# A change to a kernel

A Trainium2 kernel in raw Bass. Each change is traced through the code before it is run; then its result is given, and at the end why.

## The inputs

From the reference program:

~~~python
kernel_name = 'mk_perceiver_d2_seqx_r4_c3dc92'
~~~

The reference program's inputs, by name, type and shape:

~~~text
x: float32 [1, 128, 512]
ctx_2048: float32 [1, 12544, 512]
itok_BxS_0_1023: int32 [1, 128]
L0_xattn_W_kvc: float32 [512, 128]
L0_xattn_W_dq: float32 [512, 192]
L0_xattn_W_uq: float32 [192, 2048]
L0_xattn_W_qr: float32 [192, 1024]
L0_xattn_W_uk: float32 [128, 2048]
L0_xattn_W_kr: float32 [128, 64]
L0_xattn_W_uv: float32 [128, 2048]
L0_xattn_W_o: float32 [2048, 512]
L0_attn_proj_w: float32 [512, 512]
L0_attn_proj_b: float32 [512]
L0_attn_qkv_w: float32 [1536, 512]
L0_attn_qkv_b: float32 [1536]
L0_attn_attn_out_w: float32 [512, 512]
L0_attn_attn_out_b: float32 [512]
L0_attn_ln_g: float32 [512]
L0_attn_ln_b: float32 [512]
L0_attn_in_proj_w: float32 [2048, 512]
L0_attn_conv_w: float32 [1024, 4]
L0_attn_conv_b: float32 [1024]
L0_attn_x_proj_w: float32 [160, 1024]
L0_attn_dt_proj_w: float32 [1024, 128]
L0_attn_dt_proj_b: float32 [1024]
L0_attn_A_log: float32 [1024, 16]
L0_attn_D: float32 [1024]
L0_attn_out_proj_w: float32 [512, 1024]
L0_ffn_w1: float32 [1408, 512]
L0_ffn_w2: float32 [1408, 512]
L0_ffn_w3: float32 [512, 1408]
L1_xattn_wq: float32 [512, 512]
L1_xattn_bq: float32 [512]
L1_xattn_wkv: float32 [1024, 512]
L1_xattn_bkv: float32 [1024]
L1_xattn_wp: float32 [512, 512]
L1_xattn_bp: float32 [512]
L1_attn_wq_a: float32 [512, 384]
L1_attn_q_a_ln_w: float32 [384]
L1_attn_wq_b: float32 [384, 3072]
L1_attn_wkv_a: float32 [512, 192]
L1_attn_kv_a_ln_w: float32 [128]
L1_attn_wkv_b: float32 [128, 4096]
L1_attn_wo: float32 [2048, 512]
L1_ffn_router_w: float32 [32, 512]
L1_ffn_e_bias: float32 [32]
L1_ffn_W_gate: float32 [32, 512, 256]
L1_ffn_W_up: float32 [32, 512, 256]
L1_ffn_W_down: float32 [32, 256, 512]
L1_ffn_shared_gate: float32 [512, 512]
L1_ffn_shared_up: float32 [512, 512]
L1_ffn_shared_down: float32 [512, 512]
~~~

## The kernel

This version passes the check below. Parts that the changes do not touch are left out, as marked.

~~~python
from contextlib import ExitStack
import numpy as np
import concourse.bass as bass
from concourse import mybir
ALU = mybir.AluOpType
ACT = mybir.ActivationFunctionType
F32 = mybir.dt.float32
I32 = mybir.dt.int32
U32 = mybir.dt.uint32
F32R = mybir.dt.float32r
BF16 = mybir.dt.bfloat16
F16 = mybir.dt.float16
AX = mybir.AxisListType.X
P = 128
D = 512
KC = D // P
H = 16
LK = 12544
WIN = 9
TB = 8
NB = P // TB
WK = WIN * TB
FF = 1408
FM = FF // P
DI = 1024
DC = DI // P
NS = 16
NE = 32
# ... lines 29 to 35 stand in the diff
TILES = [n // P for n in KEYS]
NT = LK // P
MAGIC = 12582912.0
NEG = 1.0e30
L0X_W = dict(dq=0, uq=1024, qb=3072, qr=5120, uk=8960, kr=11008, kvc=11136, uv=11648, wo=13696)
L0X_T = dict(g=21888, gT=26496, g2=31104, qn=32256, qr=34304, qa=36352,
             kcT=768, kcb=8320, kr=1920, krT=3072, krm=4864, vm=6016, vneg=7168,
# ... lines 43 to 49 stand in the diff
L1X_T = dict(wqT=8192, k=(0, 2048), v=(4096, 6144), kb=(8192, 10240), vb=(12288, 14336), p=(16384, 18432),
             oT=22528, sum=20480, qT=23808, mx=23040)
L1X_K = dict(h=(14336, 16384), l=(18432, 20480), qh=8192, ql=8704)
L1X_R = dict(kh=25344, kl=27392, vh=38528, vl=40576, ch=(29440, 31488), cl=(33536, 35584), mrow=24320, ones=24832,
             mh=24960)
FILL = dict(raw_v=40576, raw=(42624, 43136, 43648), h=(44160, 44672, 45184), l=(45696, 46208, 46720),
            out=(47232, 47744, 48256))
L1A_W = dict(qbn=25344, qbp=31488, qa=34560, kva=36096, kbk=37120, kbv=39168, wo=0)
L1A_T = dict(ql=23552, qlT=23936, ckv=24320, kT=24576, kpe=24960, kn=34560, mask=36608, qc=37120, qs=38144, qn=25344,
             p=29440, v=27392, pT=25344, o=29440, rows=47872, ropes=48384, ident=48640)
MOE_W = dict(su=39680, sg=37632, router=48384, eb=48512, sd=25344,
             ring=(8192, 11264, 14336, 17408, 20480, 41728, 44800, 31488, 34560, 0, 3072, 28416, 38656))
MOE_T = dict(xg=27392, big=48608, gw=6144, gwT=7168, sm=23552, g=23872, sgt=24032, eg=24544, hh=24800, hT=25056,
# ... lines 63 to 67 left out
GROUPS = 8
PER = 4
class Steps:
    def __init__(self, sem, names):
        names = " ".join(names).split()
        self.sem, self.names, self.n = sem, names, 0
        self.at = {name: i + 1 for i, name in enumerate(names)}
        assert len(self.at) == len(names)
    def done(self, name):
        assert self.names[self.n] == name, (self.names[self.n], name)
        self.n += 1
        return self.sem, 1
    def __getitem__(self, name):
# ... lines 81 to 94 stand in the diff
    "z6 gz6 rt6 sg6 xg6 gt6"]
# ... lines 96 to 102 stand in the diff
    "xn6 xT6 sel6 pick6 gw6 xg6 gt6 sg6 x6"]
def build(nc, A, out):
    with ExitStack() as st:
        def sb(name, shape, dt=F32):
            return st.enter_context(nc.sbuf_tensor(name, shape, dt))
        def sem(name):
            return st.enter_context(nc.semaphore(name))
        big = sb("big", [P, BIG])
        base = nc.sbuf_base - 4 * BIG
        def half_tensor(name, off, *shape):
            return nc.alloc_sbuf_tensor_at(name, [P, *shape], F32R, offset=base + 4 * off)
        r = L1X_R
        wk_h = half_tensor("wk_h", r["kh"], KC, D)
# ... lines 116 to 129 left out
        ident_r = half_tensor("ident_r", L1A_T["ident"], P)
        mask_r = half_tensor("mask_r", L1A_T["mask"], 4, P)
        xres = sb("xres", [P, D])
        xn = sb("xn", [P, D])
# ... lines 134 to 144 left out
        pk = st.enter_context(nc.psum_tensor("pk", [P, 8, 512], F32))
        ident = cst[:, 0:128]
        ropeT = cst[:, 128:256]
        before = cst[:, 256:384]
# ... lines 149 to 152 left out
        def R(off, *shape, rows=P):
            n = 1
            for s in shape:
                n *= s
            v = big[0:rows, off:off + n]
            if len(shape) == 1:
                return v
            names = "abcd"[:len(shape)]
            return v.rearrange(f"p ({' '.join(names)}) -> p {' '.join(names)}",
                               **dict(zip(names, shape)))
        rows0 = R(L0A_W["rows"], 4 * D)
        fill_raw = [R(o, KC, P) for o in FILL["raw"]]
        fill_out = [R(o, D) for o in FILL["out"]]
        ctx_raw = [R(o, 4, KC, P) for o in L1X_W["raw"]]
        k_new = [R(o, 4, KB) for o in L1X_T["k"]]
        v_new = [R(o, 4, D) for o in L1X_T["v"]]
        k_old = [R(o, 4, KB) for o in L1X_T["kb"]]
        v_old = [R(o, 4, D) for o in L1X_T["vb"]]
        p_T = [R(o, 4, 512) for o in L1X_T["p"]]
        p_sum = R(L1X_T["sum"], 4, 512)
# ... lines 173 to 178 stand in the diff
        dve_s = Steps(sem("dve_steps"), DVE_STEPS)
        dve_chain = sem("dve_chain")
        act_chain = sem("act_chain")
        var_ready = sem("var_ready")
        rstd_ready = sem("rstd_ready")
# ... lines 184 to 189 stand in the diff
        gate_up_in = [[sem(f"ld_gate_up_{part}{s}") for s in range(SLOTS)] for part in "ab"]
        down_in = [sem(f"ld_down{s}") for s in range(SLOTS)]
        stored = sem("stored")
        wv_upper = sem("wv_upper_written")
        wv_split = sem("wv_split")
        wk_upper = sem("wk_upper_written")
        wk_split = sem("wk_split")
        fill_loaded = [sem("fill_keys_loaded_a"), sem("fill_keys_loaded_b"), sem("fill_keys_loaded_c")]
        fill_upper = sem("fill_upper_written")
        fill_split = sem("fill_split")
        fill_done = sem("fill_projected")
        fill_copied = sem("fill_copied")
        fill_spilled = [sem("fill_spilled_a"), sem("fill_spilled_b"), sem("fill_spilled_c")]
# ... lines 203 to 220 left out
        def quanta(b):
            keys, values = [("k", b, g) for g in range(4)], values_of(b)
            if b == BLOCKS - 2:
                return keys
            if b == BLOCKS - 1:
                return keys + values_of(b - 1) + values
            return [x for pair in zip(keys, values) for x in pair] if values else keys
        first_q = [sum(len(quanta(c)) for c in range(b)) for b in range(BLOCKS)]
        PROJECTED = first_q[-1] + len(quanta(BLOCKS - 1))
        def fill_bank(i):
            if i < 7:
                return (7, 7, 7, 4, 5, 6, 7)[i]
            if i < FILL_ON_SP:
# ... lines 234 to 240 stand in the diff
            at = BLOCKS - 1 if what == "v" and b == BLOCKS - 2 else b
            return first_q[at] + quanta(at).index((what, b, g)) + 1
        first_t = [4 * b for b in range(BLOCKS)]
        gu_done = sem("gate_up_done")
        gu_half = sem("gate_up_first_half_done")
        eg_done = sem("expert_exp_done")
        h_done = sem("expert_h_done")
        hT_done = sem("expert_h_turned")
        hTc_done = sem("expert_hT_copied")
        dn_done = sem("expert_down_done")
        y_copied = sem("expert_y_copied")
        cb_done = sem("experts_combined")
# ... lines 253 to 259 left out
        def _(sp):
# ... lines 261 to 265 left out
            sp.dma_start(seg_i[:, 1:1 + P], A["seg"].broadcast_to([P, P])).then_inc(L["seg"], 16)
# ... lines 267 to 288 left out
            sp.wait_ge(*dve_s["sub0"])
            load(R(w["proj"], 2048), "proj", "l0a_a")
            load_parts(w["qkv"], 6144, "qkv", "l0a_a")
            load(R(w["ao"], 2048), "aow", "l0a_b")
            sp.wait_ge(*pe_s["PT0"])
            load_parts(w["inp"], 8192, "inp", "l0a_c")
            sp.wait_ge(*dve_s["x1"])
            sp.dma_start(R(w["rows"], 4 * D), A["rows0"].broadcast_to([P, 4 * D])).then_inc(L["rows0"], 16)
            load_parts(FFN_W["w1"], 5632, "w1", "w1")
            load_parts(FFN_W["w2"], 5632, "w2", "w2")
            sp.wait_ge(*pe_s["v1"])
            load_parts(FFN_W["w3"], 5632, "w3", "w3")
# ... lines 301 to 306 stand in the diff
            w = L1X_W
            for i in range(FILL_ON_SP, FILLED):
                if i + 5 < FILLED:
                    sp.wait_ge(fill_split, i + 3)
                    fill_load(i + 5)
# ... lines 312 to 319 stand in the diff
                    sp.wait_ge(*pe_s["x13"])
                    ctx_block(0)
                    ctx_block(1)
            for k in range(3):
                sp.wait_ge(fill_spilled[k], 16 * ((FILLED - k + 2) // 3))
            sp.dma_start(R(w["rows"], 1024), A["rows4"].broadcast_to([P, 1024])).then_inc(L["l1x_wp"], 16)
            load(R(w["wp"], 2048), "wp", "l1x_wp")
            def spill_keys(b):
                n = KEYS[b]
                sp.wait_ge(proj_copied, copied_after(b, "k", 3))
                sp.dma_start(k_spill[b, :, :, 0:n], k_new[b % 2][:, :, 0:n]).then_inc(k_spilled[b % 2], 16)
            def spill_values(b):
# ... lines 332 to 334 left out
            def fetch(b):
                n, nt = KEYS[b], TILES[b]
                if b < 2:
                    sp.wait_ge(s_done, 4 * BLOCKS)
                    sp.wait_ge(ctx_split, BLOCKS)
# ... lines 340 to 348 left out
            for b in range(BLOCKS):
                if b + 2 < BLOCKS:
# ... lines 351 to 353 left out
                if FILLED_BLOCKS <= b < BLOCKS - 2:
# ... lines 355 to 357 left out
            spill_values(BLOCKS - 2)
            spill_values(BLOCKS - 1)
# ... lines 360 to 365 left out
            for b in range(2, BLOCKS):
                fetch(b)
                if b == 3:
                    sp.wait_ge(*dve_s["xm4"])
                    sp.dma_start(R(L1A_T["rows"], D), A["rows5"].broadcast_to([P, D])).then_inc(L["l1a_k"], 16)
# ... lines 371 to 374 left out
                if b in (7, 9, 11, 13):
                    if b == 7:
                        sp.wait_ge(s_done, 4 * BLOCKS)
                        for odd in range(2):
                            sp.wait_ge(k_spilled[odd], 16 * ((BLOCKS + 1 - odd) // 2))
                            sp.wait_ge(v_spilled[odd], 16 * values_spilled_by(BLOCKS - 1 - (BLOCKS - 1 - odd) % 2))
# ... lines 381 to 403 left out
            sp.dma_start(R(w["eb"], NE), A["ebias"].broadcast_to([P, NE])).then_inc(L["router"], 16)
            sp.dma_start(R(MOE_T["msk"], 64), A["moec"].broadcast_to([P, 64])).then_inc(L["router"], 16)
# ... lines 406 to 432 left out
        def _(pool):
# ... lines 434 to 457 left out
            lows = iter(range(FILLED))
            def low_parts(until):
                for i in lows:
                    low_part(i)
                    if i == until:
                        break
# ... lines 464 to 467 left out
            low_parts(FILLED - 1)
# ... lines 469 to 480 left out
            for b in range(BLOCKS):
# ... lines 482 to 491 left out
            key_low_parts(BLOCKS - 1)
# ... lines 493 to 497 left out
        def _(pe):
            mm = nc.tensor.matmul
            def turn(dst, src, n=P):
                return nc.tensor.transpose(dst, src, ident[0:n, 0:n])
            def turn_x(k, bank, src=xn, name=None):
                pe.wait_ge(*dve_s[f"xn{k}"])
# ... lines 504 to 512 left out
                return m
            def project(bank, w, x, n, kcs, n0=0, start=True, stop=True):
                for c in range(kcs):
                    m = mm(pk[:, bank, 0:n], x[:, c, :], w[:, c, n0:n0 + n],
                           start=(start and c == 0), stop=(stop and c == kcs - 1),
                           skip_group_check=not (start and stop))
                return m
            def bank4(b, h, rows=P, n=P):
                return pk[0:rows, b + h // 4, (h % 4) * n:(h % 4 + 1) * n]
            stage = {"passes": 0}
            bank_used = {}
            def fill(n):
                for _ in range(n):
# ... lines 526 to 533 stand in the diff
                    x, a = ((fill_h, wv_h), (fill_h, wv_l), (fill_l, wv_h))[k % 3]
                    m = mm(pk[:, fill_bank(i), :], x[i % 3][:, k // 3, :], a[:, k // 3, :], start=(k == 0),
                           stop=(k == 3 * KC - 1), skip_group_check=True)
                    if k == 3 * KC - 1:
                        m.then_inc(fill_done, 1)
                    stage["passes"] += 1
            w, t = L0X_W, L0X_T
            pe.wait_ge(L["cst"], 16)
            turn_x(0, 0)
            pe.wait_ge(L["l0x_q"], 16)
            pe.wait_ge(*dve_s["xT0"])
            wdq = R(w["dq"], KC, 2 * P)
            for h in range(2):
# ... lines 547 to 556 left out
            for h in range(H):
                mm(bank4(2, h), wuq[:, h, :], qc[:, 0, :], start=(h % 4 == 0), stop=False, skip_group_check=True)
            for h in range(H):
                m = mm(bank4(2, h), wqb[0:64, h, :], qc[0:64, 1, :], start=False, stop=True, skip_group_check=True)
# ... lines 561 to 573 left out
            for h in range(H):
                m = mm(bank4(2, h), wuk[:, h, :], qn[:, h, :], start=True, stop=True)
# ... lines 576 to 600 left out
            fill(12)
# ... lines 602 to 606 left out
            fill(12)
# ... lines 608 to 612 left out
            for b in range(NB):
                m = turn(bank4(3, b, rows=WK), R(t["kcb"], NB, WK)[:, b, :])
            m.then_inc(*pe_s.done("kb"))
            fill(8)
# ... lines 617 to 625 left out
            fill(48)
            pe.wait_ge(*dve_s["P0"])
            pr = R(t["s"], NB, WK)
            for b in range(NB):
                m = turn(bank4(0, b, rows=WK), pr[:, b, :])
            m.then_inc(*pe_s.done("PT0"))
            fill(4)
            pe.wait_ge(*dve_s["PT0"])
            pe.wait_ge(*act_s["PT0"])
            pT, kb = R(t["pT"], NB, P, rows=WK), R(t["kb"], NB, P, rows=WK)
            pe.wait_ge(fill_copied, 6)
            for b in range(NB):
                if b == 12:
# ... lines 639 to 644 stand in the diff
            ocT, wuv = R(t["ocT"], H, P), R(w["uv"], H, P)
            for h in range(H):
                m = mm(bank4(0, h), wuv[:, h, :], ocT[:, h, :], start=True, stop=True)
            m.then_inc(*pe_s.done("oh0"))
            fill(8)
            pe.wait_ge(*dve_s["oh0"])
            pe.wait_ge(*act_s["oh0"])
            pe.wait_ge(L["l0x_o"], 16)
            project(4, R(w["wo"], H, D), R(t["ohT"], H, P), D, H).then_inc(*pe_s.done("y0"))
            w, t = L0A_W, L0A_T
            fill(16)
            turn_x(1, 0)
            fill(4)
            pe.wait_ge(*dve_s["xT1"])
            pe.wait_ge(L["l0a_a"], 64)
            project_T(1, R(w["proj"], KC, D), xT, 4, KC).then_inc(*pe_s.done("h1"))
            fill(4)
            pe.wait_ge(*dve_s["h1"])
            hT = R(t["hT"], KC, P)
# ... lines 664 to 669 stand in the diff
            weight_mean(0)
            pe.wait_ge(*dve_s["qk1"])
            qk = R(t["qkT"], 8, P)
            for h in range(8):
                r = 64 * (h % 2)
                m = mm(pk[:, h % 2, (h // 2) * P:(h // 2 + 1) * P], qk[r:r + 64, h // 2, :],
                       qk[r:r + 64, 4 + h // 2, :], start=True, stop=True)
            m.then_inc(*pe_s.done("S1"))
            fill(32)
            pe.wait_ge(*dve_s["P1"])
            pr = R(t["p"], 8, P)
            for h in range(8):
                m = turn(bank4(0, h), pr[:, h, :])
            m.then_inc(*pe_s.done("PT1"))
            fill(8)
            pe.wait_ge(*dve_s["PT1"])
            pT = R(t["pT"], 8, P)
            v = R(t["v"], D)
            for h in range(8):
                r = 64 * (h % 2)
                m = mm(pk[r:r + 64, 2, (h // 2) * P:(h // 2 + 1) * P], v[:, h * 64:(h + 1) * 64],
                       pT[:, (h % 2) * 4 + h // 2, :], start=True, stop=True)
            m.then_inc(*pe_s.done("c1"))
            fill(6)
# ... lines 694 to 701 stand in the diff
            pe.wait_ge(L["l0a_c"], 64)
            inp = R(w["inp"], KC, 2048)
            project_T(0, inp, xT, 8, KC).then_inc(*pe_s.done("u2"))
            weight_mean(2)
            project_T(2, inp, xT, 8, KC, m0=8).then_inc(*pe_s.done("z2"))
            fill(36)
            pe.wait_ge(*act_s["cs2"])
            pe.wait_ge(L["l0a_d"], 32)
            pe.wait_ge(*dve_s["gam2"])
            uc = R(t["uc"], DC, P)
            xp = R(w["xp"], DC, 160)
            for c in range(DC):
                m = mm(pk[:, 4, 0:P], xp[:, c, 0:P], uc[:, c, :], start=(c == 0), stop=(c == DC - 1))
            m.then_inc(*pe_s.done("dt2"))
            for c in range(DC):
                m = mm(pk[0:32, 5, 0:P], xp[:, c, P:160], uc[:, c, :], start=(c == 0), stop=(c == DC - 1))
            m.then_inc(*pe_s.done("bc2"))
            fill(6)
# ... lines 720 to 746 stand in the diff
            w, t = FFN_W, FFN_T
            fill(14)
            turn_x(3, 7)
            fill(2)
            pe.wait_ge(*dve_s["xT3"])
            pe.wait_ge(*act_s["wt0"])
            pe.wait_ge(fill_copied, FILLED - 2)
            project_T(0, R(w["w1"], KC, FF), xT, FM, KC).then_inc(*pe_s.done("x13"))
            pe.wait_ge(*act_s["wt1"])
            pe.wait_ge(fill_copied, FILLED - 1)
            project_T(3, R(w["w2"], KC, FF), xT, FM, KC).then_inc(*pe_s.done("x23"))
            fill(8)
            assert stage["passes"] == 3 * KC * FILLED
            pe.wait_ge(*dve_s["h3"])
            pe.wait_ge(*act_s["wt2"])
# ... lines 762 to 789 left out
            def scores(b, g):
                n = KEYS[b]
                if 4 * b + g == 0:
                    pe.wait_ge(*dve_s["q4s"])
                pe.wait_ge(key_split, 4 * b + g + 1)
                if 4 * b + g:
                    pe.wait_ge(max_done, 4 * b + g)
                for k, (q, x) in enumerate(((q_h, key_h), (q_l, key_h), (q_h, key_l))):
                    for j in range(4):
                        r = slice(32 * j, 32 * j + 32)
                        m = mm(pk[:, j, 0:n], q[r, g, :], x[b % 2][r, g, 0:n], start=(k == 0), stop=(k == 2),
                               skip_group_check=True)
                m.then_inc(s_done, 1)
# ... lines 803 to 830 left out
            def quantum(what, b, g):
                (project_keys if what == "k" else project_values)(b, g)
            pe.wait_ge(fill_copied, FILLED)
            pe.wait_ge(wk_split, 1)
            pe.wait_ge(ctx_split, 1)
            for what, c, g in quanta(0):
                if g == 3:
                    pe.wait_ge(*dve_s["x3"])
                quantum(what, c, g)
            pe.wait_ge(*dve_s["wqT4"])
            turn_x(4, 0)
            pe.wait_ge(ctx_split, 2)
            quantum(*quanta(1)[0])
            pe.wait_ge(*dve_s["xT4"])
# ... lines 845 to 862 stand in the diff
            for c in range(KC):
                for m_ in range(KC):
                    m = turn(pk[:, c, m_ * P:(m_ + 1) * P], wp[:, m_, c * P:(c + 1) * P])
            m.then_inc(*pe_s.done("wpT4"))
            pe.wait_ge(*dve_s["xm4"])
            pe.wait_ge(proj_copied, PROJECTED)
            for g in range(4):
                m = turn(pk[:, 4, g * P:(g + 1) * P], xn[:, g * P:(g + 1) * P])
            m.then_inc(*pe_s.done("m4"))
            pe.wait_ge(*act_s["wpT4"])
            pe.wait_ge(*dve_s["m4"])
            turned_scores(0)
# ... lines 875 to 887 left out
            for c in range(KC):
                m = turn(pk[:, 1, c * P:(c + 1) * P], xn[:, c * P:(c + 1) * P])
# ... lines 890 to 926 left out
            for k, half in enumerate("ab"):
# ... lines 928 to 932 left out
                for h in heads:
                    mm(bank4(2, place(h)), qn[:, h, :], kn[:, h, :], start=False, stop=False, skip_group_check=True)
                pe.wait_ge(*dve_s["qp5" + half])
                for q_part, c in ((qc5, 1), (qs5, 2)):
                    for h in heads:
                        r = slice(64 * (h % 2), 64 * (h % 2) + 64)
                        m = mm(bank4(2, place(h)), q_part[r, h // 2, :], ckT[r, c, :], start=False, stop=(c == 2),
# ... lines 940 to 945 left out
            for k, half in enumerate("ab"):
                pe.wait_ge(*dve_s["P5" + half])
                for i in range(8 * k, 8 * k + 8):
                    m = turn(bank4(2, i), pr[:, i, :])
# ... lines 950 to 953 left out
            by_place = sorted(range(H), key=place)
# ... lines 955 to 979 left out
            for c in range(KC):
                m = mm(pk[:, 5 + c // 2, (c % 2) * NE * CAP:(c % 2 + 1) * NE * CAP], xn[:, c * P:(c + 1) * P],
# ... lines 982 to 1043 left out
        def _(act):
            def copy(dst, src):
                return nc.scalar.activation(dst, src, ACT.Copy)
            def two(name, off, bank, n=512, rows=P):
                act.wait_ge(*pe_s[name])
                return copy(R(off + 2 * n, 2, n, rows=rows), pk[0:rows, bank + 2:bank + 4, 0:n])
            t = L0X_T
            two("q_nope0", t["qn"], 2).then_inc(*act_s.done("qn0"))
# ... lines 1052 to 1068 left out
            def fill_take(i):
# ... lines 1070 to 1072 left out
                copy(fill_out[i % 3], pk[:, fill_bank(i), :]).then_inc(fill_copied, 1)
                if i + 3 < FILLED:
                    fill_high(i + 3)
                if i < FILL_ON_SP:
                    fill_load(i + 5)
                    act.wait_ge(fill_copied, i + 1)
                    act.dma_start(v_spill[i // 4, :, i % 4, :], fill_out[i % 3]).then_inc(fill_spilled[i % 3], 16)
            taken = iter(range(FILLED))
            def fill_takes(until):
                for i in taken:
                    fill_take(i)
                    if i == until:
                        break
# ... lines 1086 to 1090 left out
            fill_takes(1)
            two("kb", t["kb"], 3, rows=WK).then_inc(*act_s.done("kb"))
            fill_takes(3)
# ... lines 1094 to 1096 left out
            fill_takes(5)
            two("PT0", t["pT"], 0, rows=WK).then_inc(*act_s.done("PT0"))
            fill_takes(6)
# ... lines 1100 to 1105 left out
            two("oh0", t["ohT"], 0).then_inc(*act_s.done("oh0"))
            t = L0A_T
            fill_takes(9)
            act.wait_ge(*dve_s["sub1"])
            p1 = R(t["p"], 8 * P)
            nc.scalar.activation(p1, p1, ACT.Exp, scale=0.125).then_inc(*act_s.done("P1"))
# ... lines 1112 to 1117 left out
                wk = R(FFN_W[n], 5632)
                nc.scalar.activation(wk, wk, ACT.Identity, bias=sc[:, 117:118]).then_inc(*act_s.done(f"wt{k}"))
            fill_takes(12)
            act.wait_ge(*dve_s["gam0"])
            ternary_round(0, "w1")
            fill_takes(15)
            act.wait_ge(*dve_s["gam1"])
            ternary_round(1, "w2")
            act.wait_ge(*pe_s["z2"])
            nc.scalar.activation(R(t["sz"], 2, 512), pk[:, 2:4, :], ACT.Silu).then_inc(*act_s.done("z2"))
            fill_takes(17)
            act.wait_ge(*dve_s["conv2"])
            ucf = R(t["uc"], 1024)
# ... lines 1131 to 1137 stand in the diff
            act.wait_ge(L["cols"], 16)
            eA, dl = cols[:, 76:204], R(t["dl"], DC, P)
            nc.scalar.activation(eA, eA, ACT.Exp).then_inc(act_chain, 1)
            act.wait_ge(act_chain, 1)
            nc.scalar.activation(eA, eA, ACT.Copy, scale=-1.0).then_inc(*act_s.done("eA2"))
            act.wait_ge(*act_s["eA2"])
            act.wait_ge(*dve_s["gam2"])
            ternary_round(2, "w3")
            fill_takes(30)
            def decay(c, half):
                dA = R(t["dA"] + (c % 2) * 2048, NS, P)
                for s in range(8 * half, 8 * half + 8):
                    m = nc.scalar.activation(dA[:, s, :], dl[:, c, :], ACT.Exp,
                                             scale=cols[:, 76 + c * NS + s:77 + c * NS + s])
                return m
            act.wait_ge(*dve_s["delta2"])
            for c in range(DC):
# ... lines 1155 to 1164 stand in the diff
            fill_takes(FILLED - 2)
            act.wait_ge(*pe_s["y2"])
            act.wait_ge(L["l1x_k"], 16)
            copy(wk_h[:, :, :], R(L1X_W["raw_k"], KC, D)).then_inc(wk_upper, 1)
            act.wait_ge(*pe_s["x13"])
            e = R(FFN_T["e"], FF)
            nc.scalar.activation(e[:, 0:1024], pk[:, 0:2, :], ACT.Sigmoid)
            nc.scalar.activation(e[:, 1024:FF], pk[:, 2, 0:384], ACT.Sigmoid).then_inc(*act_s.done("e3"))
            scale = float(32.0 ** -0.5)
            def ctx_high(b):
                nt = TILES[b]
                act.wait_ge(L[f"ctx{b % 2}"], 16 * (b // 2 + 1))
                if b >= 2:
                    act.wait_ge(proj_done, first_q[b - 1])
                nc.scalar.activation(ctx_h[b % 2][:, 0:nt], ctx_raw[b % 2][:, 0:nt], ACT.Copy).then_inc(ctx_upper, 1)
            def take(b, what, g):
                i = copied_after(b, what, g) - 1
                act.wait_ge(proj_done, i + 1)
                if what == "k":
# ... lines 1184 to 1194 left out
                if what == "k":
# ... lines 1196 to 1211 left out
            fill_takes(FILLED - 1)
# ... lines 1213 to 1215 left out
            for b in range(BLOCKS):
                for i, (what, c, g) in enumerate(quanta(b)):
                    take(c, what, g)
                    if i == 1 and b >= 1 and b + 1 < BLOCKS:
# ... lines 1220 to 1228 left out
            two("kn5", t["kn"], 4).then_inc(*act_s.done("kn5"))
            two("qn5", t["qn"], 0).then_inc(*act_s.done("qn5"))
# ... lines 1231 to 1243 left out
            nc.scalar.activation(pk[:, 3:5, :], ones[:, 0:1].unsqueeze(2).broadcast_to([P, 2, 512]), ACT.Copy,
                                 scale=0.0).then_inc(*act_s.done("z6"))
            act.wait_ge(*dve_s["x5"])
            nc.scalar.activation(R(t["gw"], 1024), ones[:, 0:1].broadcast_to([P, 1024]), ACT.Copy,
# ... lines 1248 to 1267 left out
        def _(dve):
            V = nc.vector
            n_chain = [0]
            def link(ins):
                n_chain[0] += 1
                ins.then_inc(dve_chain, 1)
                dve.wait_ge(dve_chain, n_chain[0])
            def step(ins, name):
                ins.then_inc(*dve_s.done(name))
                dve.wait_ge(*dve_s[name])
            def two(name, off, bank, n=512, rows=P, key=None):
                dve.wait_ge(*pe_s[name])
                step(V.tensor_copy(R(off, 2, n, rows=rows), pk[0:rows, bank:bank + 2, 0:n]), key)
            def layernorm(n, src, dst, key):
# ... lines 1282 to 1287 left out
                step(ins, key) if key else link(ins)
# ... lines 1289 to 1291 left out
            def bc(ap, *shape):
                return ap.broadcast_to(list(shape))
# ... lines 1294 to 1297 left out
            layernorm(0, xres[:, :], xn[:, :], "xn0")
# ... lines 1299 to 1306 left out
            two("q_nope0", t["qn"], 2, key="qn0")
# ... lines 1308 to 1324 left out
            dmin = xn[:, 0:P]
            link(V.tensor_copy(xn[:, P:2 * P], seg_i[:, 1:1 + P]))
            link(V.tensor_scalar(dmin, xn[:, P:2 * P], 8.0, None, ALU.min))
# ... lines 1328 to 1345 left out
            two("kb", t["kb"], 3, rows=WK, key="kb")
# ... lines 1347 to 1357 left out
            two("PT0", t["pT"], 0, rows=WK, key="PT0")
# ... lines 1359 to 1364 left out
            two("oh0", t["ohT"], 0, key="oh0")
            dve.wait_ge(*pe_s["y0"])
            step(V.tensor_tensor(xres[:, :], pk[:, 4, :], xres[:, :], ALU.add), "x1")
            w, t = L0A_W, L0A_T
            layernorm(1, xres[:, :], xn[:, :], "xn1")
            copy_xT(1, 0)
            dve.wait_ge(*pe_s["h1"])
# ... lines 1372 to 1378 left out
            def banks(b, n):
                return pk[:, b:b + n // 4, :].rearrange("p b (h t) -> p (b h) t", h=4)
# ... lines 1381 to 1390 left out
            add_cols(R(t["hT"], KC, P), banks(1, 4), 0, 4, "h1")
            step(weight_sum(0, "w1"), "wsum0")
            dve.wait_ge(*pe_s["qk1"])
            add_cols(R(t["qkT"], 8, P), banks(2, 8), 4, 8, "qk1")
            dve.wait_ge(*pe_s["v1"])
            dve.wait_ge(L["rows0"], 16)
            step(V.tensor_tensor(R(t["v"], D), pk[:, 4, :], rows0[:, 0:D], ALU.add), "v1")
            weight_gamma(0)
            dve.wait_ge(*pe_s["S1"])
            p3 = R(t["p"], 8, P)
            link(V.tensor_reduce(sc[:, 16:24], banks(0, 8), AX, ALU.max))
            step(V.tensor_tensor(p3, banks(0, 8), bc(sc[:, 16:24].unsqueeze(2), P, 8, P), ALU.subtract), "sub1")
            dve.wait_ge(*act_s["P1"])
            link(V.tensor_reduce(sc[:, 32:40], p3, AX, ALU.add))
            link(V.reciprocal(sc[:, 48:56], sc[:, 32:40]))
            step(V.tensor_tensor(p3, p3, bc(sc[:, 48:56].unsqueeze(2), P, 8, P), ALU.mult), "P1")
            dve.wait_ge(*pe_s["PT1"])
            step(V.tensor_copy(R(t["pT"], 2, 512), pk[:, 0:2, :]), "PT1")
            dve.wait_ge(*pe_s["c1"])
            step(V.tensor_copy(R(t["cT"], 512), pk[:, 2, :]), "c1")
            step(weight_sum(1, "w2"), "wsum1")
            dve.wait_ge(*pe_s["ao1"])
            ao = R(t["ao"], D)
            step(V.tensor_tensor(ao, pk[:, 3, :], rows0[:, D:2 * D], ALU.add), "ao1")
            layernorm(2, ao, xn[:, :], None)
            link(V.tensor_tensor(xn[:, :], xn[:, :], rows0[:, 2 * D:3 * D], ALU.mult))
            step(V.tensor_tensor(xn[:, :], xn[:, :], rows0[:, 3 * D:4 * D], ALU.add), "xn2")
            u = R(t["u"], DC, P + 3)
# ... lines 1419 to 1424 left out
            dve.wait_ge(*pe_s["u2"])
            step(V.tensor_copy(u[:, :, 3:P + 3], banks(0, 8)), "u2")
            uc = R(t["uc"], DC, P)
            for c in range(DC):
                m = V.tensor_scalar(uc[:, c, :], u[:, c, 0:P], cols[:, 12 + 4 * c:13 + 4 * c], cols[:, 44 + c:45 + c],
                                    ALU.mult, ALU.add)
            link(m)
            for j in range(1, 4):
                for c in range(DC):
                    m = V.scalar_tensor_tensor(out=uc[:, c, :], in0=u[:, c, j:j + P], scalar=cols[:, 12 + 4 * c + j:13 + 4 * c + j],
                                               in1=uc[:, c, :], op0=ALU.mult, op1=ALU.add)
                if j < 3:
                    link(m)
                else:
                    step(m, "conv2")
            clamp(1, "w2")
            dve.wait_ge(*act_s["cs2"])
            dve.wait_ge(*pe_s["dt2"])
            dve.wait_ge(*pe_s["bc2"])
            link(V.tensor_copy(R(t["Bb"], P), pk[:, 4, 0:P]))
            step(V.tensor_copy(xn[0:32, 0:P], pk[0:32, 5, 0:P]), "dtbc2")
            dve.wait_ge(*pe_s["dl2"])
            dl, dlf = R(t["dl"], DC, P), R(t["dl"], 1024)
# ... lines 1448 to 1454 stand in the diff
            link(V.tensor_tensor(na, na, yf, ALU.mult))
            link(V.tensor_tensor(z2, na, na, ALU.mult))
            link(V.tensor_scalar(yf, z2, 1.0 / 17, None, ALU.mult))
            for k in (15, 13, 11, 9, 7, 5, 3):
                link(V.scalar_tensor_tensor(out=yf, in0=yf, scalar=1.0 / k, in1=z2, op0=ALU.add, op1=ALU.mult))
            link(V.scalar_tensor_tensor(out=yf, in0=yf, scalar=1.0, in1=na, op0=ALU.add, op1=ALU.mult))
            link(V.tensor_scalar(dlf, dlf, 0.0, None, ALU.max))
            step(V.scalar_tensor_tensor(out=dlf, in0=yf, scalar=2.0, in1=dlf, op0=ALU.mult, op1=ALU.add), "delta2")
# ... lines 1463 to 1484 stand in the diff
            dve.wait_ge(*pe_s["y2"])
            link(V.tensor_tensor(xres[:, :], pk[:, 4, :], xres[:, :], ALU.add))
            step(V.tensor_tensor(xres[:, :], xres[:, :], ao, ALU.add), "x2")
            def fake_quant(parts, k, name):
                n = len(parts)
                for j, a in enumerate(parts):
                    m = V.tensor_reduce(sc[:, k + j:k + j + 1], a, AX, ALU.max, apply_absolute_value=True)
                link(m)
                link(V.tensor_scalar(sc[:, k + n:k + 2 * n], sc[:, k:k + n], 1.0 / 127.0, 1e-8, ALU.mult, ALU.max))
                link(V.reciprocal(sc[:, k + 2 * n:k + 3 * n], sc[:, k + n:k + 2 * n]))
                for j, a in enumerate(parts):
                    m = V.tensor_scalar(a, a, sc[:, k + 2 * n + j:k + 2 * n + j + 1], MAGIC, ALU.mult, ALU.add)
# ... lines 1497 to 1504 left out
            layernorm(3, xres[:, :], xn[:, :], "xn3")
# ... lines 1506 to 1522 left out
            layernorm(4, xres[:, :], xn[:, :], None)
            fake_quant([xn[:, :]], 16, "xn4")
# ... lines 1525 to 1528 left out
            link(V.memset(xn[:, :], 0.0))
# ... lines 1530 to 1532 left out
            for b in range(BLOCKS):
# ... lines 1534 to 1541 left out
            dve.wait_ge(max_done, 4 * BLOCKS)
# ... lines 1543 to 1546 left out
            parts = xn[:, :].rearrange("p (g j r) -> p g j r", g=4, j=4)
# ... lines 1548 to 1563 left out
            heads = xn[:, :].rearrange("p (h d) -> p h d", h=H)
            link(V.tensor_tensor(heads, pk[:, 0, :].rearrange("p (h d) -> p h d", h=H), bc(sc[:, 16:32].unsqueeze(2), P, H, 32), ALU.mult))
            link(V.tensor_tensor(xn[:, :], xn[:, :], R(w["rows"], D), ALU.add))
            fake_quant([xn[:, :]], 32, "o4")
# ... lines 1568 to 1576 left out
            step(V.tensor_scalar(xn[:, :], xres[:, :], sc[:, 8:9], rstd[:, 5:6], ALU.subtract, ALU.mult), "xn5")
# ... lines 1578 to 1581 left out
            turned = xn[:, 0:P]
            def mean_square(n, src, c, key=None):
# ... lines 1584 to 1608 left out
            two("kn5", t["kn"], 4, key="kn5")
            link(V.tensor_copy(ident_r[:, :], ident))
            step(V.tensor_scalar(mask_r[:, :, :], bc(causal.unsqueeze(1), P, 4, P), -1.0, 1.0e30, ALU.add, ALU.mult), "mask5")
            two("qn5", t["qn"], 0, key="qn5")
# ... lines 1613 to 1619 left out
            for k, half in enumerate("ab"):
                hs = slice(8 * k, 8 * k + 8)
                dve.wait_ge(*pe_s["S5" + half])
                link(V.tensor_reduce(sc[:, 16 + 8 * k:24 + 8 * k], banks(2 + 2 * k, 8), AX, ALU.max))
                step(V.tensor_tensor(p3[:, hs, :], banks(2 + 2 * k, 8), bc(sc[:, 16 + 8 * k:24 + 8 * k].unsqueeze(2), P, 8, P),
                                     ALU.subtract), "sub5" + half)
            for k, half in enumerate("ab"):
                hs = slice(8 * k, 8 * k + 8)
                dve.wait_ge(*act_s["P5" + half])
                link(V.tensor_reduce(sc[:, 32 + 8 * k:40 + 8 * k], p3[:, hs, :], AX, ALU.add))
                link(V.reciprocal(sc[:, 48 + 8 * k:56 + 8 * k], sc[:, 32 + 8 * k:40 + 8 * k]))
                step(V.tensor_tensor(p3[:, hs, :], p3[:, hs, :], bc(sc[:, 48 + 8 * k:56 + 8 * k].unsqueeze(2), P, 8, P),
# ... lines 1632 to 1643 left out
            step(V.tensor_scalar(xn[:, :], xres[:, :], sc[:, 8:9], rstd[:, 8:9], ALU.subtract, ALU.mult), "xn6")
# ... lines 1645 to 1727 left out
def kernel(**inputs):
    import concourse.bacc as bacc
    from concourse.bass_utils import run_bass_kernel_spmd as run
    I = {k: np.asarray(v) for k, v in inputs.items()}
# ... lines 1732 to 1758 left out
    a["cols"] = np.ascontiguousarray(cc([
        col(I[p + "proj_b"]), col(I[p + "qkv_b"][:1024]), I[p + "conv_w"].reshape(DC, P, 4).transpose(1, 0, 2).reshape(P, -1),
        col(I[p + "conv_b"]), col(I[p + "dt_proj_b"]), col(I[p + "D"]), col(I["L1_xattn_bq"]), col(I["L1_xattn_bkv"][:D]),
        I[p + "A_log"].reshape(DC, P, NS).transpose(1, 0, 2).reshape(P, -1)], axis=1))
# ... lines 1763 to 1803 left out
    A = {k: nc.dram_tensor("in_" + k, v.shape, mybir.dt.from_np(v.dtype), kind="ExternalInput").ap() for k, v in a.items()}
    out = nc.dram_tensor("out", (P, D), F32, kind="ExternalOutput").ap()
# ... lines 1806 to 1808 left out
~~~

## The check

Each version is built for the chip and then run in the instruction-level simulator with its race detector on. The run must end, and the outputs must be finite and agree with the reference within bounds. A version can fail by a data race, a semaphore race, a deadlock, NaN or inf, wrong values, a read of memory that it has not written, or a refusal by the build. The simulator fills memory that was never written with NaN and refuses most reads of bytes that still belong to an earlier tile. The race detector takes semaphore waits and drains, with what follows from them, as order. Queue order serves between TensorE's matmuls and transposes, except in the row-tile case below; on another engine it does not order a compute instruction's write after an earlier compute instruction's read, whatever the distance. It also counts as data races, when nothing orders them, two engines on one PSUM bank and 32-partition quadrant, reads included; two matmuls from different row tiles of one tiling mode into one bank and quadrant; and two Pool instructions in which different Q7 cores both read or both write the same 16 partitions, the cores being counted from each operand's start partition. A wait on an engine's compute instruction covers its earlier compute instructions. Most reads of SBUF or PSUM bytes last written under another tensor's name are refused, padding included.

## Change 1, to the kernel above

~~~diff
--- before.py
+++ after.py
@@ -29,7 +29,7 @@
 CAP = 5
 KB = 512
 BLOCKS = (LK + KB - 1) // KB
-FILLED = 56
+FILLED = 80
 FILL_ON_SP = 20
 FILLED_BLOCKS = FILLED // 4
 KEYS = [min(KB, LK - b * KB) for b in range(BLOCKS)]
@@ -43,7 +43,7 @@
              kb=26496, s=32256, pT=21888, ocT=23936, ohT=28288)
 L0A_W = dict(proj=0, qkv=2048, ao=8192, inp=30336, xp=6656, dt=5632, out=30336, rows=28288)
 L0A_T = dict(hT=21504, qkT=22016, v=23040, p=23552, pT=24576, cT=25600, ao=21504,
-             u=26112, sz=22016, uc=23040, dl=24064, ud=25088, Bb=26112, dA=34432, dB=(28288, 8192, 5632))
+             u=26112, sz=22016, uc=23040, dl=24064, ud=25088, Bb=26112, dA=34432, dB=28288, Cb=8192)
 FFN_W = dict(w1=10240, w2=15872, w3=0)
 FFN_T = dict(e=22016, h=23424)
 L1X_W = dict(raw_k=35584, wq=8192, wpT=42752, wp=44800, rows=46848, raw=(10240, 12288))
@@ -81,14 +81,14 @@
         return self.sem, self.at[name]
 PE_STEPS = [
     "xT0 q_latent0 q_nope0 q_rope0 q_abs0 g0 g1 g2 g3 g4 g5 g6 g7 g8 kc kr krT kb S0 PT0 oc oh0 y0",
-    "xT1 h1 qk1 v1 gam0 S1 PT1 c1 ao1 gam1 xT2 u2 gam2 z2 dt2 bc2 dl2 B2 C2 ys0 ys1 ys2 ys3 ys4 ys5 ys6 ys7 y2",
+    "xT1 h1 qk1 v1 gam0 S1 PT1 c1 ao1 gam1 xT2 u2 gam2 z2 dt2 bc2 dl2 y2",
     "xT3 x13 x23 y3",
     "wqT4 xT4 q4 wpT4 m4 oq4 den4 oT4 y4",
     "xT5 ckv5 ql5 kT5 qlT5 kn5 qn5 qp5a qp5b S5a S5b v5 PT5a PT5b o5a o5b y5",
     "xT6 rt6 sg6 pos6 xg6 gt6 su6 sd6"]
 ACT_STEPS = [
     "qn0 qa0 g1 g3 g5 g7 kb P0 PT0 oc oh0",
-    "P1 wr0 wr1 z2 cs2 wt0 Bb2 y_exp2 eA2 wr2 dA0 dA1 dA2 dA3 dA4 dA5 dA6 dA7 wt1 wt2",
+    "P1 wr0 wr1 z2 cs2 wt0 y_exp2 eA2 wr2 dA0 dA1 dA2 dA3 dA4 dA5 dA6 dA7 wt1 wt2",
     "e3",
     "wqT4 wpT4 on4",
     "kn5 qn5 P5a P5b v5 PT5a o5a",
@@ -96,7 +96,7 @@
 DVE_STEPS = [
     "xn0 xT0 idx qc0 qn0 qr0 qa0 g0 g2 g4 g6 g8 kc kr krT kb sub0 P0 PT0 oc oh0 x1",
     "xn1 xT1 h1 wsum0 qk1 v1 gam0 sub1 P1 PT1 c1 wsum1 ao1 xn2 xT2 gam1 wsum2 wc0 gam2 u2 conv2 wc1 dtbc2 "
-    "dlin2 sp2 Bb2 delta2 ud2 sc0 hc0 sc1 hc1 sc2 hc2 sc3 hc3 sc4 hc4 sc5 hc5 sc6 hc6 sc7 hc7 y2s y2 wc2 x2",
+    "dlin2 sp2 delta2 ud2 sc0 ys0 sc1 ys1 sc2 ys2 sc3 ys3 sc4 ys4 sc5 ys5 sc6 ys6 sc7 ys7 y2s y2 wc2 x2",
     "xn3 xT3 wq4 h3 x3",
     "wqT4 xn4 xT4 q4 q4s wp4_0 wp4_1 wp4_2 wp4_3 xb4 xm4 m4 o4 oT4 x4",
     "xn5 xT5 kpe5 kT5 ql5 qlT5 kn5 mask5 qn5 qp5a qp5b sub5a sub5b P5a P5b PT5b o5b x5",
@@ -173,6 +173,7 @@
         qT = R(L1X_T["qT"], 4, P)
         peak = R(L1X_T["mx"], BLOCKS, H)
         k_spill = nc.dram_tensor("k_spill", (BLOCKS, P, 4, KB), F32).ap()
+        bc_rows = nc.dram_tensor("bc_rows", (2, NS * P), F32).ap()
         v_spill = nc.dram_tensor("v_spill", (BLOCKS, P, 4, D), F32).ap()
         pe_s = Steps(sem("pe_steps"), PE_STEPS)
         act_s = Steps(sem("act_steps"), ACT_STEPS)
@@ -184,6 +185,8 @@
         consts_set = sem("consts_set")
         gathered = sem("gathered")
         gathered2 = sem("gathered2")
+        bc_out = sem("state_rows_out")
+        bc_spread = sem("state_rows_spread")
         loads = {n: sem("ld_" + n) for n in (
             "x cst seg l0x_q l0x_a l0x_r l0x_b l0x_c l0x_d l0x_o cols rows0 wv l0a_a l0a_b l0a_c l0a_d l0a_o w1 w2 w3 l1x_wq l1x_wp l1x_k "
             "ctx0 ctx1 l1a_q l1a_k l1a_o router shared shared_d").split()}
@@ -234,7 +237,7 @@
                 return 7 - i % 2
             if i >= FILLED - 2:
                 return 5 + i % 2
-            return (2, 3, 1)[(i - FILL_ON_SP) % 3] if i < 41 else 2 + i % 2
+            return (2, 3, 1)[(i - FILL_ON_SP) % 3]
         def values_spilled_by(b):
             return sum(c % 2 == b % 2 for c in range(FILLED_BLOCKS, b + 1))
         def copied_after(b, what, g):
@@ -301,6 +304,12 @@
             load(R(w["xp"], 1280), "xp", "l0a_d")
             load(R(w["dt"], 1024), "dt", "l0a_d")
             sp.wait_ge(*pe_s["z2"])
+            sp.wait_ge(*dve_s["dtbc2"])
+            sp.dma_start(bc_rows.rearrange("a (s t) -> (a s) t", s=NS), xn[0:32, 0:P]).then_inc(bc_out, 16)
+            sp.wait_ge(bc_out, 16)
+            sp.wait_ge(*pe_s["dl2"])
+            sp.dma_start(R(L0A_T["Bb"], NS * P), bc_rows[0:1, :].broadcast_to([P, NS * P])).then_inc(bc_spread, 16)
+            sp.dma_start(R(L0A_T["Cb"], NS * P), bc_rows[1:2, :].broadcast_to([P, NS * P])).then_inc(bc_spread, 16)
             load_parts(w["out"], 4096, "outp", "l0a_o")
             def ctx_block(b):
                 sp.dma_start(ctx_raw[b % 2][:, 0:TILES[b]], A["ctxT"][:, 4 * b:4 * b + TILES[b]]).then_inc(L[f"ctx{b % 2}"], 16)
@@ -312,8 +321,7 @@
                 sp.wait_ge(fill_copied, i + 1)
                 sp.dma_start(v_spill[i // 4, :, i % 4, :], fill_out[i % 3]).then_inc(fill_spilled[i % 3], 16)
                 if i == FILLED - 5:
-                    sp.wait_ge(*dve_s["hc7"])
-                    sp.wait_ge(*pe_s["ys7"])
+                    sp.wait_ge(*dve_s["ys7"])
                     load(R(w["raw_k"], 2048), "wk", "l1x_k")
                     load(R(w["wq"], 2048), "wq", "l1x_wq")
                 if i == FILLED - 2:
@@ -526,8 +534,8 @@
                     i, k = divmod(stage["passes"], 3 * KC)
                     if k == 0:
                         pe.wait_ge(fill_split, i + 1)
-                        if i == FILL_ON_SP + 2:
-                            pe.wait_ge(*dve_s["Bb2"])
+                        if i == FILL_ON_SP:
+                            pe.wait_ge(*act_s["z2"])
                         if fill_bank(i) in bank_used:
                             pe.wait_ge(fill_copied, bank_used[fill_bank(i)] + 1)
                         bank_used[fill_bank(i)] = i
@@ -639,6 +647,7 @@
                     pe.wait_ge(fill_copied, 7)
                 m = mm(bank4(4, b), kb[:, b, :], pT[:, b, :], start=True, stop=True)
             m.then_inc(*pe_s.done("oc"))
+            fill(8)
             pe.wait_ge(*dve_s["oc"])
             pe.wait_ge(*act_s["oc"])
             pe.wait_ge(L["l0x_d"], 16)
@@ -664,6 +673,7 @@
             qkv = R(w["qkv"], KC, 3 * D)
             project_T(2, qkv, hT, 8, KC).then_inc(*pe_s.done("qk1"))
             project(4, qkv, hT, D, KC, n0=2 * D).then_inc(*pe_s.done("v1"))
+            fill(10)
             def weight_mean(k):
                 pe.wait_ge(*dve_s[f"wsum{k}"])
                 mm(pk[:, 5, k:k + 1], ones[:, :], sc[:, 104 + k:105 + k], start=True, stop=True).then_inc(*pe_s.done(f"gam{k}"))
@@ -694,8 +704,9 @@
             pe.wait_ge(*dve_s["c1"])
             pe.wait_ge(L["l0a_b"], 16)
             project(3, R(w["ao"], KC, D), R(t["cT"], KC, P), D, KC).then_inc(*pe_s.done("ao1"))
+            fill(12)
             weight_mean(1)
-            fill(30)
+            fill(18)
             turn_x(2, 4)
             fill(6)
             pe.wait_ge(*dve_s["xT2"])
@@ -720,27 +731,7 @@
             pe.wait_ge(*dve_s["dtbc2"])
             pe.wait_ge(*act_s["z2"])
             project_T(4, R(w["dt"], 1, DI), R(t["Bb"], 1, P), 8, 1).then_inc(*pe_s.done("dl2"))
-            bcT = xn[0:32, 0:P]
-            for s in range(NS):
-                m = mm(bank4(0, s), ident[0:32, s:s + 1].broadcast_to([32, P]), bcT, start=True, stop=True)
-            m.then_inc(*pe_s.done("B2"))
-            pe.wait_ge(*dve_s["dlin2"])
-            pe.wait_ge(fill_copied, FILL_ON_SP)
-            for s in range(NS):
-                m = mm(bank4(4, s), ident[0:32, NS + s:NS + s + 1].broadcast_to([32, P]), bcT, start=True, stop=True)
-            m.then_inc(*pe_s.done("C2"))
-            pe.wait_ge(*act_s["Bb2"])
-            fill(180)
-            for c in range(DC):
-                pe.wait_ge(*dve_s[f"hc{c}"])
-                if c == 4:
-                    pe.wait_ge(fill_copied, 41)
-                hc = R(t["dB"][c % 3], NS, P)
-                for s in range(NS):
-                    m = mm(pk[:, c // 4, (c % 4) * P:(c % 4 + 1) * P], ident, hc[:, s, :],
-                           start=(s == 0), stop=(s == NS - 1))
-                m.then_inc(*pe_s.done(f"ys{c}"))
-                fill(30 if c < DC - 1 else 18)
+            fill(678)
             pe.wait_ge(*dve_s["y2"])
             pe.wait_ge(L["l0a_o"], 32)
             project(4, R(w["out"], DC, D), R(t["ud"], DC, P), D, DC).then_inc(*pe_s.done("y2"))
@@ -845,18 +836,21 @@
             pe.wait_ge(*act_s["wqT4"])
             project_T(1, R(t["wqT"], KC, D), xT, 4, KC).then_inc(*pe_s.done("q4"))
             quantum(*quanta(1)[1])
-            scores(0, 0)
-            scores(0, 1)
+            units = iter(range(4 * BLOCKS))
+            def next_scores():
+                for u in units:
+                    scores(u // 4, u % 4)
+                    break
+            next_scores()
             for b in range(1, BLOCKS):
                 pe.wait_ge(ctx_split, b + 1)
-                tail = 0
                 for what, c, g in quanta(b)[2 if b == 1 else 0:]:
-                    if b == BLOCKS - 1 and what == "v" and tail < 4:
-                        scores(b, tail)
-                        tail += 1
+                    if b == BLOCKS - 1 and what == "v":
+                        next_scores()
                     quantum(what, c, g)
                     if what == "k":
-                        scores(b - 1, g)
+                        next_scores()
+            assert not list(units)
             pe.wait_ge(max_done, 4 * BLOCKS)
             for j in range(4):
                 pe.wait_ge(*dve_s[f"wp4_{j}"])
@@ -1131,7 +1125,6 @@
             nc.scalar.activation(ucf, ucf, ACT.Silu).then_inc(*act_s.done("cs2"))
             ternary(0, "w1")
             fill_takes(19)
-            two("B2", t["Bb"], 0).then_inc(*act_s.done("Bb2"))
             act.wait_ge(*dve_s["sp2"])
             na = R(t["dA"], 1024)
             nc.scalar.activation(na, na, ACT.Exp).then_inc(*act_s.done("y_exp2"))
@@ -1155,10 +1148,9 @@
                 if c >= 2:
                     act.wait_ge(*dve_s[f"sc{c - 2}"])
                 decay(c, 0)
-                if c < 2:
-                    fill_takes(31 + 2 * c)
+                fill_takes(30 + 5 * c + 2)
                 decay(c, 1).then_inc(*act_s.done(f"dA{c}"))
-                fill_takes((32, 34, 36, 39, 41, 44, 46, 49)[c])
+                fill_takes(30 + 5 * c + 4)
             fill_takes(FILLED - 3)
             ternary(1, "w2")
             ternary(2, "w3")
@@ -1448,7 +1440,6 @@
             add_cols(dl, banks(4, 8), 52, 8, "dlin2")
             na, yf, z2 = R(t["dA"], 1024), R(t["dA"] + 1024, 1024), R(t["ud"], 1024)
             step(V.scalar_tensor_tensor(out=na, in0=dlf, scalar=-1.0, in1=dlf, op0=ALU.mult, op1=ALU.min), "sp2")
-            two("B2", t["Bb"], 0, key="Bb2")
             dve.wait_ge(*act_s["y_exp2"])
             link(V.tensor_scalar(yf, na, 2.0, None, ALU.add))
             link(V.reciprocal(yf, yf))
@@ -1463,22 +1454,22 @@
             ud = R(t["ud"], DC, P)
             step(V.tensor_tensor(ud, dl, uc, ALU.mult), "ud2")
             Bb = R(t["Bb"], NS, P)
-            dve.wait_ge(*act_s["Bb2"])
-            dve.wait_ge(*pe_s["C2"])
+            Cb = R(t["Cb"], NS, P)
+            dve.wait_ge(bc_spread, 32)
             for c in range(DC):
-                dA, hs = R(t["dA"] + (c % 2) * 2048, NS, P), R(t["dB"][c % 3], NS, P)
-                dAf, hsf = R(t["dA"] + (c % 2) * 2048, NS * P), R(t["dB"][c % 3], NS * P)
-                if c >= 3:
-                    dve.wait_ge(*pe_s[f"ys{c - 3}"])
+                dA, hs = R(t["dA"] + (c % 2) * 2048, NS, P), R(t["dB"], NS, P)
+                dAf, hsf = R(t["dA"] + (c % 2) * 2048, NS * P), R(t["dB"], NS * P)
                 link(V.tensor_tensor(hs, bc(ud[:, c, :].unsqueeze(1), P, NS, P), Bb, ALU.mult))
                 dve.wait_ge(*act_s[f"dA{c}"])
                 link(V.memset(dA[:, :, 0:1], 0.0))
                 step(V.tensor_tensor_scan(hsf, dAf, hsf, 0.0, ALU.mult, ALU.add), f"sc{c}")
-                step(V.tensor_tensor(hs, banks(4, 16), hs, ALU.mult), f"hc{c}")
-            dve.wait_ge(*pe_s["ys7"])
+                link(V.tensor_tensor(hs, Cb, hs, ALU.mult))
+                for n in (8, 4, 2):
+                    link(V.tensor_tensor(hs[:, 0:n, :], hs[:, 0:n, :], hs[:, n:2 * n, :], ALU.add))
+                step(V.tensor_tensor(dl[:, c, :], hs[:, 0, :], hs[:, 1, :], ALU.add), f"ys{c}")
             for c in range(DC):
                 m = V.scalar_tensor_tensor(out=ud[:, c, :], in0=uc[:, c, :], scalar=cols[:, 60 + c:61 + c],
-                                           in1=pk[:, c // 4, (c % 4) * P:(c % 4 + 1) * P], op0=ALU.mult, op1=ALU.add)
+                                           in1=dl[:, c, :], op0=ALU.mult, op1=ALU.add)
             step(m, "y2s")
             step(V.tensor_tensor(R(t["ud"], 1024), R(t["ud"], 1024), R(t["sz"], 1024), ALU.mult), "y2")
             clamp(2, "w3")
~~~

### Trace

**Step 1. The hunks, in order.**
- `FILLED` goes from 56 to 80. `BLOCKS` is 25, so `FILLED_BLOCKS` becomes 20.
- `L0A_T`: `dB` is one buffer at 28288; `Cb` is new at 8192.
- Step names: `B2 C2 ys*` leave PE, `Bb2` leaves ACT and DVE, and `hc*` becomes `ys*` on DVE.
- New DRAM tensor `bc_rows`; new semaphores `bc_out` and `bc_spread`.
- `fill_bank`: from i = 20 on, banks 2, 3, 1 in rotation.
- SP: one store of `xn[0:32, 0:P]` and two broadcast loads into `Bb` and `Cb`; the raw_k load now waits for DVE `ys7`.
- PE `fill`: at i = 20 it waits for ACT `z2`, where i = 22 waited for `Bb2`.
- PE: `fill(8)` after `oc`, `fill(10)` after `v1`, 12 + 18 around `weight_mean(1)`, and `fill(678)` in place of the state matmuls.
- PE: layer-1 scores are issued one unit at a time.
- ACT: the `B2` copy goes and the `fill_takes` counts change.
- DVE: a scan, a product with `Cb`, then a tree sum into `dl`.

**Step 2. Fill passes.** The assert needs 3·4·80 = 960. The old total was 672. Removed: 30 + 180 + 7·30 + 18 = 438. Added: 8 + 10 + 12 + 18 + 678 = 726. 672 − 438 + 726 = 960, so the assert holds.

**Step 3. Where each fill index lands.** The retained calls before `oc` are 12, 12, 8, 48 and 4, which is 84 passes. The new `fill(8)` covers passes 84 to 91, that is i = 7, k = 0 to 7. The `fill(10)` runs 124 to 133 (i = 10, 11) and the `fill(12)` runs 180 to 191 (i = 15). Fill 20 starts at pass 240, inside `fill(36)` after `z2`. By `dl2` there are 258 passes, so fill 21 is half done.

**Step 4. Banks of the `fill(8)` after `oc`.** `fill_bank(7)` fails `i < 7` and satisfies `i < FILL_ON_SP`, so it returns `7 - i % 2` = 6. What does `oc` occupy? `mm(bank4(4, b), ...)` for b = 0 to 15 writes bank 4 + b//4: banks 4, 5, 6 and 7, with b = 8 to 11 in bank 6. The wait for `fill_copied, 7` at b = 12 agrees, since fill 6 held bank 7.

So fill 7 with `start=True` writes bank 6 straight after `oc`. Is the reader of `oc` finished by then? Before the change, `pe.wait_ge(*dve_s["oc"])` and `pe.wait_ge(*act_s["oc"])` stood ahead of any further fill. Now `fill(8)` comes before both.

**Step 5. Could fill 7's own waits close it?** At k = 0 it waits for `fill_split, 8`, and for `fill_copied` at `bank_used[6] + 1` = 6, because fill 5 was last in bank 6. `fill_copied` 6 was already met before `oc`.

For `fill_split` 8 the upstream ACT work is `fill_load(7)`, issued in `fill_take(2)`, and `fill_high(7)`, issued in `fill_take(4)`. Both lie inside `fill_takes(5)`, ahead of `two("PT0", ...)` and so ahead of ACT's `oc` step. Pool's low-part lines are partly left out, but nothing printed makes low part 7 wait for the copies of `oc`. No wait orders fill 7 after the read of bank 6.

**Step 6. Who reads bank 6, and what follows.** The copies of `oc` are in left-out lines, but both ACT and DVE have an `oc` step, and `ocT` (16·128 columns) needs all four banks. Some ACT or DVE instruction therefore reads b = 8 to 11 from bank 6 after PE `oc`. TensorE then writes the same bank and all four quadrants with nothing between. The Trainium skill's PSUM page says that a TensorE write against a ScalarE or VectorE read of one bank and quadrant is a collision the hardware does not arbitrate. The data is overwritten too.

**Step 7. The other added fills.** After `v1` the live banks are 2 and 3 (`qk1`), 4 (`v1`) and 5; fills 10 and 11 use 7 and 6. After `ao1` (bank 3), fill 15 uses 6. Fill 20 enters bank 2, which held `z2`; the new wait for `act_s["z2"]` covers its Silu read. Fill 22 takes bank 1 at pass 264, after PE waited for `dtbc2`, which follows DVE `u2`. These are ordered.

**Step 8. `Bb`, `Cb` and `bc_rows`.** The store from `xn` waits for `dtbc2`, and SP waits for `bc_out` 16 before reading it back. `Bb` (26112 to 28160) covers `u`, whose last DVE reads precede `dtbc2`, and the `dl2` operand, covered by the wait for PE `dl2`. `Cb` (8192 to 10240) was the `ao` weight, read by PE long before `dl2`; `w1` starts at 10240. DVE waits for `bc_spread` 32, both loads complete. The later rewrite of `xn` follows that wait, and SP had passed `bc_out` by then. `dB` reuses the `rows0` bytes, last read by DVE before `xn2`, a waited step.

**Step 9. Tree sum and `dl`.** The halves 8, 4, 2 and the final pair sum 16 states, each linked. Writing `dl[:, c, :]` follows the wait for `dA{c}`, so ACT's reads of that slice are over. `raw_k` and `wq` overwrite `dA` and `Cb` only after `ys7`.

**Step 10. Progress and scores.** ACT takes 30 + 5c + 4 per chunk, 69 at c = 7, then 77; PE issues through fill 77 in `fill(678)` before waiting for DVE `y2`. SP's `ys7` wait at i = 75 needs `dA7`, which comes after take 67. No cycle appears. Score units: 1 + 24·4 = 97, and the value quanta of the last block supply the other three.

**Step 11. Forecast.** The one fault found is the unordered write to bank 6 by fill 7 against the copy of `oc`. It comes early, and the detector counts it whether or not the values survive. A data race is expected first. The residual doubt is an unseen order in Pool's low-part lines.

Verdict before the run: it fails with a data race (chance of passing: 6 in 100).

### Result

The version failed with a data race.

~~~text
PsumBankConflict: PSUM bank conflict (core 0): Activation READ(pk) and the earlier PE WRITE(pk) both use PSUM bank 6, partitions 0-31, and nothing orders them: the earlier instruction is PE instruction #330 and engine Activation is only synchronized with PE instructions through #322.
Prior Instruction I-1709 :  PE Matmult out=[dt.float32@pk_set+3072:[[4096, 128], [1, 512]]] in=[dt.float32r@wv_l_52_set+1024:[[2048, 128], [1, 512]], dt.float32r@fill_h_1_58_set+256:[[512, 128], [1, 128]]] start_tensor_calc=False stop_tensor_calc=False tile_size=(128, 128) tile_position=(0, 0) 
Current Instruction I-10662 : ACT Activation wait:S[pe_steps]>=21 out=[dt.float32@big_set+24000:[[48768, 128], [128, 16], [1, 8]]] in=[dt.float32@pk_set+3072:[[4096, 128], [1, 128]], 0, 1, 0] func=ActivationFunctionType.Copy 
~~~

## Trying a fix

Steps 4 to 6 found this fault. `pk_set+3072` is bank 6; `fill_h_1` and both offsets of 256 and 1024 give fill 7, k = 7, the last of the eight added passes. PE #322 is `oc`, step 21, and #330 lies eight later. The copy to 24000 is `ocT` plus 64. The fill must follow both `oc` waits.

~~~diff
--- before.py
+++ after.py
@@ -648,7 +648,7 @@
                 m = mm(bank4(4, b), kb[:, b, :], pT[:, b, :], start=True, stop=True)
             m.then_inc(*pe_s.done("oc"))
-            fill(8)
             pe.wait_ge(*dve_s["oc"])
             pe.wait_ge(*act_s["oc"])
+            fill(8)
             pe.wait_ge(L["l0x_d"], 16)
             ocT, wuv = R(t["ocT"], H, P), R(w["uv"], H, P)
~~~

Both readers of `oc` have then finished before fill 7 writes bank 6, and `oh0` uses banks 0 to 3 beside it. The passes stay 960 and every later fill keeps its index. Fill 7 waits only for `fill_split` 8 and `fill_copied` 6, whose ACT work precedes the `oc` copies, so no cycle appears. The remaining risk is a second fault that the early race hid, in the broadcast rows, the tree sum or the reordered scores; a pass is likely. Chance of passing: 84 in 100.

The patched version passed the check.

The patch cures the fault: the run confirms that fill 7 behind both `oc` waits is ordered, and the pass total and the score units still hold. It gives up the overlap of these eight passes with the copies of `oc`; they now stand between those copies and the `oh0` matmuls. That both engines copy `oc` rested on left-out lines; the message shows only ACT's read. The patched version was not run on a chip.

## Why change 1 failed

The rule is in the check and the message: two engines on one PSUM bank and quadrant need an order, reads included. Before the change the waits for `dve_s["oc"]` and `act_s["oc"]` stood ahead of any further fill; the fill's own `bank_used` wait covers only fill 5.

A chip would be exposed too: the Trainium skill's PSUM page says such a collision is not arbitrated and spoils the read, and fill 7 overwrites `oc` (not run).

The trace in hindsight. The forecast was right, by the right cause. Steps 4 to 6 decided it.

Step 10 is false in "1 + 24·4 = 97" and "the other three". The loop takes `quanta(1)[2:]`, which skips at least one key quantum. If `values_of(1)` is empty, as 20 filled blocks suggest, two are skipped: 1 + 2 + 23·4 = 95, and five must come from the last block's values. `values_of` is left out; the patched version's run shows that `assert not list(units)` holds.

Three smaller statements are also false, without effect on the verdict. Step 1 says that `fill_bank` rotates banks 2, 3 and 1 from i = 20 on, but fills 78 and 79 take banks 5 and 6 through `i >= FILLED - 2`. Step 8 says that `rows0` is last read before `xn2`, but the `xn2` step itself reads `rows0[:, 3 * D:4 * D]`; DVE waits for that step, so the reuse by `dB` is still ordered. Step 5 says that both `fill_take(2)` and `fill_take(4)` lie inside `fill_takes(5)`, but `fill_takes(3)` already makes take 2; both still come before the `PT0` copy.

Steps 5 and 6 rested on unseen Pool lines and unseen copies of `oc`. The message settles what the verdict needed: ACT reads bank 6, and nothing orders that read with fill 7.

To carry over. When filler matmuls are moved to just after a producer step, work out which fill index and PSUM bank they reach there, and check that the waits for that bank's readers come before them.
